# A change to a kernel

A Trainium2 kernel in raw Bass. Each change is traced through the code before it is run; then its result is given, and at the end why.

## The inputs

The reference program's inputs, by name, type and shape:

~~~text
x: float32 [16, 1024, 256]
adj: float32 [16, 1024, 1024]
L0_gnn_W1: float32 [5, 256, 512]
L0_gnn_b1: float32 [5, 512]
L0_gnn_W2: float32 [5, 512, 256]
L0_gnn_b2: float32 [5, 256]
L0_gnn_fusion_w: float32 [5]
L1_gnn_W: float32 [256, 256]
L1_gnn_bW: float32 [256]
L1_gnn_wai: float32 [1, 256]
L1_gnn_bai: float32 [1]
L1_gnn_waj: float32 [1, 256]
L1_gnn_baj: float32 [1]
L2_gnn_eps: float32 [1]
L2_gnn_W1: float32 [256, 512]
L2_gnn_b1: float32 [512]
L2_gnn_W2: float32 [512, 256]
L2_gnn_b2: float32 [256]
L3_gnn_epsilon: float32 []
L3_gnn_W1: float32 [256, 1024]
L3_gnn_b1: float32 [1024]
L3_gnn_rms_weight: float32 [1024]
L3_gnn_W2: float32 [1024, 256]
L3_gnn_b2: float32 [256]
~~~

## The kernel

This version passes the check below. Parts that the changes do not touch are left out, as marked.

~~~python
from contextlib import ExitStack
import concourse.bass as bass
from concourse import mybir
F32 = mybir.dt.float32
F32R = mybir.dt.float32r
ALU = mybir.AluOpType
ACT = mybir.ActivationFunctionType
AX = mybir.AxisListType
P = 128
GRAPHS, NODES, D = 16, 1024, 256
NT = NODES // P
DT = D // P
HALF = 512
CR = 2
HID2, HID3 = 512, 1024
HT2, HT3 = HID2 // P, HID3 // P
LN_EPS, RMS_EPS = 1e-5, 1e-6
SLOPE = 0.2
MASKED, SINK = -9.0e15, -1.0e9
L0_NODES, L0_HID = 25, 512
GROUP_RUNS = [[(0, 25)], [(0, 9)], [(0, 1), (9, 6)], [(6, 3), (12, 3)], [(3, 3), (9, 3)]]
NG = len(GROUP_RUNS)
PAD = 32
PER = P // PAD
T0 = GRAPHS // PER
def group_size(g):
    return sum(n for _, n in GROUP_RUNS[g])
def row(ap):
    return ap.rearrange("(a n) -> a n", a=1)
def adj_resnorm(nc, x, adj, L0_W1, L0_b1, L0_W2, L0_b2, L0_fusion_w, W, bW, wai, bai, waj, baj,
                eps2, L2_W1, L2_b1, L2_W2, L2_b2, eps3, L3_W1, L3_b1, rms_w, L3_W2, L3_b2, out):
    x_l0 = nc.dram_tensor("x_after_l0", (GRAPHS, L0_NODES, D), F32, kind="Internal").ap()
    with ExitStack() as ctx:
        def sb(name, shape, dt=F32, c=ctx):
            return c.enter_context(nc.sbuf_tensor(name, shape, dt))
        def sem(name):
            return ctx.enter_context(nc.semaphore(name))
        ident = sb("ident", [P, P])
        ones = sb("ones", [P, 2])
# ... lines 40 to 55 left out
        banks = [ctx.enter_context(nc.psum_tensor(f"bank{i}", [P, HALF], F32)) for i in range(8)]
# ... lines 57 to 64 left out
def prologue(nc, ctx, sem, banks, ident, ones, WT_hi, WT_lo, W12_hi, W12_lo, W13_hi, W13_lo,
# ... lines 66 to 69 left out
    ROWS = T0 * P
    KH = L0_HID // P
    with ExitStack() as pro:
        def sb(name, shape, dt=F32):
            return pro.enter_context(nc.sbuf_tensor(name, shape, dt))
# ... lines 75 to 94 left out
        AT = sb("AT", [P, NG, T0, P])
        XaT = [sb(f"XaT{g}", [P, DT, GRAPHS * group_size(g)]) for g in range(NG)]
        H1 = sb("H1", [P, 2, KH, T0 * PER, PAD])
        Z = sb("Z", [P, 2, T0, D])
# ... lines 99 to 120 left out
        with nc.Block() as block:
# ... lines 122 to 146 left out
                def column(dst, src):
                    act.dma_start(dst, src).then_inc(s_cload, 16)
# ... lines 149 to 196 left out
            @block.gpsimd
            def _(pool):
                nc.gpsimd.memset(A0[:, 0], 0.0).then_inc(s_zero, 1)
                nc.gpsimd.memset(X0[:], 0.0).then_inc(s_zero, 1)
                nc.gpsimd.memset(ident[:], 0.0).then_inc(s_ident, 1)
                nc.gpsimd.memset(ones[:], 1.0).then_inc(s_ident, 1)
                nc.gpsimd.memset(neg_half[:], -0.5).then_inc(s_ident, 1)
                pool.wait_ge(s_ident, 3)
                nc.gpsimd.affine_select(out=ident[:], in_=ident[:], compare_op=ALU.not_equal, fill=1.0, base=0,
                                        pattern=[[-1, P]], channel_multiplier=1).then_inc(s_ident, 1)
                nc.gpsimd.memset(H1[:], 0.0).then_inc(s_zero, 1)
                pool.wait_ge(s_deg, 1)
                nc.gpsimd.tensor_tensor(dtmp[:], dinv[:], neg_half[:], ALU.pow).then_inc(s_pow, 1)
                for i in range(NG * T0):
                    pool.wait_ge(s_or, i + 1)
                    if i >= T0:
                        pool.wait_ge(s_acc, i - T0 + 1)
                    nc.gpsimd.tensor_tensor(X0[:, i % T0, :], X0[:, i % T0, :], Or[:, i % 2, :],
                                            ALU.add).then_inc(s_acc, 1)
            @block.vector
            def _(dve):
                steps = [0]
                def step(ins):
                    steps[0] += 1
                    ins.then_inc(s_dve, 1)
                    dve.wait_ge(s_dve, steps[0])
# ... lines 223 to 243 left out
                step(nc.vector.tensor_scalar(deg0[:], deg[:], 0.0, None, ALU.is_equal))
                nc.vector.tensor_tensor(dinv[:], deg[:], deg0[:], ALU.add).then_inc(s_deg, 1)
                dve.wait_ge(s_pow, 1)
                step(nc.vector.tensor_scalar(deg0[:], deg0[:], -1.0, 1.0, ALU.mult, ALU.add))
# ... lines 248 to 260 left out
                def bank():
                    dve.wait_ge(s_mm, n[0] + 1)
                    n[0] += 1
                    return banks[(n[0] - 1) % 6]
# ... lines 265 to 271 left out
                src = bank()
                nc.vector.tensor_tensor(c_cols[:], src[:, 0:2], ba[:], ALU.add).then_inc(s_ev, 1)
                dve.wait_ge(s_fus, 1)
                step(nc.vector.reciprocal(fus_r[:], fus_s[:]))
# ... lines 276 to 389 left out
def layers(nc, sb, sem, banks, ident, ones, WT_hi, WT_lo, W12_hi, W12_lo, W13_hi, W13_lo,
# ... lines 391 to 397 left out
    a_hi, a_lo = sb("a_hi", [P, DT, HALF], F32R), sb("a_lo", [P, DT, HALF], F32R)
    hid = sb("hid", [P, HT3, HALF])
    scratch = sb("scratch", [P, NODES])
    sq = scratch[:].rearrange("p (i n) -> p i n", i=2)
# ... lines 402 to 409 left out
    ve, rstd = sb("ve", [P, 4, NT]), sb("rstd", [P, 4, NT])
    qi, qj = sb("qi", [P, NT]), sb("qj", [P, NT])
    ai, aj = sb("ai", [P, NT]), sb("aj", [P, NT])
    shift, floor = sb("shift", [P, NT]), sb("floor", [P, NT])
    top, neg_top = sb("top", [P, NT]), sb("neg_top", [P, NT])
    total, sink, sink_arg = sb("total", [P, NT]), sb("sink", [P, NT]), sb("sink_arg", [P, NT])
    den, rden, covered = sb("den", [P, NT]), sb("rden", [P, NT]), sb("covered", [P, NT])
    ms, rms = sb("ms", [P, 2, 4]), sb("rms", [P, 2, 4])
    held, held_pool = sb("held", [P, 9]), sb("held_pool", [P, 1])
    mvs = [mv0, mv, mv, mv3]
    agg_pair = [banks[0:2], banks[2:4]]
    hid_bank = banks[0:2]
    sum_bank, row_bank = banks[2], banks[3]
    turn_bank = banks[4:6]
    out_bank = banks[6:8]
    s_att_in = [sem(f"adj_rows_loaded{t}") for t in range(NT)]
    s_col_in = [sem(f"adj_cols_loaded{i}") for i in range(CR)]
    s_x_in = [sem(f"x_loaded{t}") for t in range(NT)]
    s_stored = [sem(f"out_stored{t}") for t in range(NT)]
    s_turned = [sem(f"turn_bank_written{i}") for i in range(2)]
    s_turn_hi = [sem(f"turn_bank_hi_taken{i}") for i in range(2)]
    s_turn_free = [sem(f"turn_bank_read{i}") for i in range(2)]
    s_agg, s_a_hi, s_a_lo = sem("agg_done"), sem("a_hi_ready"), sem("a_lo_ready")
    s_hid_mm, s_relu = sem("hidden_bank_written"), sem("hidden2_relu")
    s_sq, s_sq_sum = sem("hidden3_squared"), sem("squares_added")
    s_rms_sum, s_ms, s_rms, s_rms_row = sem("squares_summed"), sem("mean_square"), sem("rms_factor"), sem("rms_row")
    s_scaled, s_silu = sem("hidden_scaled"), sem("hidden_silu")
    s_out, s_res = sem("out_bank_written"), sem("residual_added")
# ... lines 438 to 443 left out
    s_mask, s_leaky, s_masked, s_top, s_exp = sem("mask"), sem("leaky"), sem("masked"), sem("row_tops"), sem("exps")
    s_sink_arg, s_sink, s_den0, s_rden, s_den = (sem("sink_arg"), sem("sink"), sem("den"), sem("rden"),
                                                 sem("denominators"))
    HALF_TILES = range(4)
    USES = 2 * NT + 1
    def turn_att_use(b, k):
        return b * USES + 1 + k
    def turn_aj_use(b):
        return b * USES
    def turn_col_use(b, k):
        return b * USES + 1 + NT + k
    def hi_use(b, k, col):
        return b * 2 * NT + (NT if col else 0) + k
    def agg_count(b, layer, h):
        return b * 6 + 2 * (layer - 1) + h + 1
    def out_count(b, layer, h, j):
        return b * 12 + 4 * (layer - 1) + 2 * h + j + 1
    def hid_count(b, layer, h, m):
        return b * 24 + (h * HT2 if layer == 2 else 2 * HT2 + h * HT3) + m + 1
    def hid3_count(b, h, m):
        return b * 2 * HT3 + h * HT3 + m + 1
    def half_count(b, h):
        return b * 2 + h + 1
    def x_count(b, norm, t):
        return b * 3 * NT + norm * NT + t + 1
    def tiles(h):
        return range(4 * h, 4 * h + 4)
    with nc.Block() as block:
# ... lines 472 to 480 left out
            def load_row(b, t):
                sp.dma_start(att[:, t, :], adj[b, t * P:(t + 1) * P, :]).then_inc(s_att_in[t], 16)
# ... lines 483 to 489 left out
            def store(b, t, buf):
                sp.wait_ge(s_y[3], b * NT + t + 1)
                sp.dma_start(out[b, t * P:(t + 1) * P, :], x_bufs[buf][:, t, :]).then_inc(s_stored[t], 16)
            def next_x(b, t, buf):
                sp.wait_ge(s_stored[t], (b - 1) * 16)
                load_x(b, t, buf)
            def graph(b, buf, first, last):
                load_col(b, 0, first)
                load_col(b, 1, first)
                if first:
                    sp.wait_ge(s_y[0], NT)
                if not first:
                    for t in tiles(0):
                        store(b - 1, t, 1 - buf)
                if not last:
                    for t in tiles(0):
                        if first:
                            load_x(b + 1, t, 1 - buf)
                        else:
                            next_x(b + 1, t, 1 - buf)
                    sp.wait_ge(s_turned[1], turn_att_use(b, NT - 1) + 1)
                    for t in range(4):
                        load_row(b + 1, t)
                if not first:
                    for t in tiles(1):
                        store(b - 1, t, 1 - buf)
                load_col(b, 2)
                if not last:
                    for t in tiles(1):
                        if first:
                            load_x(b + 1, t, 1 - buf)
                        else:
                            next_x(b + 1, t, 1 - buf)
                load_col(b, 3)
                for k in range(4, NT):
                    load_col(b, k)
                    if not last:
                        load_row(b + 1, k)
# ... lines 528 to 541 left out
        def _(pe):
            def turn_free(i, use):
                pe.wait_ge(s_turn_free[i], use)
            def turn_att(b, k):
                for i in range(2):
                    turn_free(i, turn_att_use(b, k))
                    if k == 0 and i == 0:
                        pe.wait_ge(s_exp, (b + 1) * NT)
                    for j in HALF_TILES:
                        mm = nc.tensor.transpose(turn_bank[i][:, j * P:(j + 1) * P],
                                                 att[:, 4 * i + j, k * P:(k + 1) * P], ident[:])
                    mm.then_inc(s_turned[i], 1)
            def turn_col(b, k):
                pe.wait_ge(s_diag, b * NT + k + 1)
                for i in range(2):
                    turn_free(i, turn_col_use(b, k))
                    for j in HALF_TILES:
                        mm = nc.tensor.transpose(turn_bank[i][:, j * P:(j + 1) * P],
                                                 adj_col[:, k % CR, 4 * i + j, :], ident[:])
                    mm.then_inc(s_turned[i], 1)
            def aj_rows(b, first):
                pe.wait_ge(s_aj, b + 1)
                for i in range(2):
                    if not first:
                        turn_free(i, turn_aj_use(b))
                    for j in HALF_TILES:
                        t = 4 * i + j
                        mm = nc.tensor.matmul(turn_bank[i][:, j * P:(j + 1) * P], aj[:, t:t + 1].to_broadcast([P, P]),
                                              ident[:], start=True, stop=True)
                    mm.then_inc(s_turned[i], 1)
            def turned(use):
                for i in range(2):
                    pe.wait_ge(s_turn_free[i], use + 1)
            def x_ready(b, layer, k):
                pe.wait_ge(s_x_lo, x_count(b, layer - 1, k))
            def agg_step(layer, k, h):
                cols = slice(h * HALF, (h + 1) * HALF)
                extra = layer == 2 and k // 4 == h
                for d in range(DT):
                    dst = agg_pair[h][d]
                    hi, lo = x_hi[:, k, d * P:(d + 1) * P], x_lo[:, k, d * P:(d + 1) * P]
                    done = k == NT - 1
                    nc.tensor.matmul(dst[:], hi, mt_hi[:, k, cols], start=k == 0, stop=False)
                    nc.tensor.matmul(dst[:], hi, mt_lo[:, k, cols], start=False, stop=False)
                    mm = nc.tensor.matmul(dst[:], lo, mt_hi[:, k, cols], start=False, stop=done and not extra)
                    if extra:
                        own = dst[:, (k % 4) * P:(k % 4 + 1) * P]
                        nc.tensor.matmul(own, hi, cI2_hi[:], start=False, stop=False)
                        nc.tensor.matmul(own, hi, cI2_lo[:], start=False, stop=False)
                        mm = nc.tensor.matmul(own, lo, cI2_hi[:], start=False, stop=done)
                if k == NT - 1:
                    mm.then_inc(s_agg, 1)
            def a_ready(b, layer, h):
                pe.wait_ge(s_a_lo, agg_count(b, layer, h))
            def out_free(b, layer, h, j):
                n = 4 * (layer - 1) + 2 * h + j
                pe.wait_ge(s_res, b * 12 + n - 1)
            def attention_out(b, h, first):
                a_ready(b, 1, h)
                for j in range(2):
                    if not (first and h == 0):
                        out_free(b, 1, h, j)
                    for t in range(2):
                        dst = out_bank[j][:, t * D:(t + 1) * D]
                        cols = slice((2 * j + t) * P, (2 * j + t + 1) * P)
                        for d in range(DT):
                            for n, (l, r) in enumerate(((a_hi, WT_hi), (a_hi, WT_lo), (a_lo, WT_hi))):
                                mm = nc.tensor.matmul(dst, l[:, d, cols], r[:, d, :], start=(d == 0 and n == 0),
                                                      stop=(d == DT - 1 and n == 2))
                    mm.then_inc(s_out, 1)
            def hidden_tile(b, layer, h, m):
                i = h * (HT2 if layer == 2 else HT3) + m
                if i >= 2:
                    if layer == 2:
                        pe.wait_ge(s_relu, b * 2 * HT2 + i - 1)
                    else:
                        pe.wait_ge(s_sq, b * 2 * HT3 + i - 1)
                w_hi, w_lo = (W12_hi, W12_lo) if layer == 2 else (W13_hi, W13_lo)
                cols = slice(m * P, (m + 1) * P)
                for d in range(DT):
                    for n, (l, r) in enumerate(((w_hi, a_hi), (w_hi, a_lo), (w_lo, a_hi))):
                        mm = nc.tensor.matmul(hid_bank[i % 2][:], l[:, d, cols], r[:, d, :], start=(d == 0 and n == 0),
                                              stop=(d == DT - 1 and n == 2))
                mm.then_inc(s_hid_mm, 1)
            def second_step(b, layer, h, m):
                W2, count = (W22, HT2) if layer == 2 else (W23, HT3)
                if m == 0:
                    for j in range(2):
                        out_free(b, layer, h, j)
                if layer == 2:
                    pe.wait_ge(s_relu, b * 2 * HT2 + h * HT2 + m + 1)
                    src = hid[:, h * HT2 + m, :]
                else:
                    pe.wait_ge(s_silu, hid3_count(b, h, m))
                    src = hid[:, m, :]
                for t in HALF_TILES:
                    mm = nc.tensor.matmul(out_bank[t // 2][:, t % 2 * D:(t % 2 + 1) * D], src[:, t * P:(t + 1) * P],
                                          W2[:, m, :], start=(m == 0 and t % 2 == 0), stop=(m == count - 1 and t % 2 == 1))
                    if m == count - 1 and t % 2 == 1:
                        mm.then_inc(s_out, 1)
            def rms_sum(b, h):
                pe.wait_ge(s_sq_sum, b * 2 * (HT3 - 1) + (h + 1) * (HT3 - 1))
                if h == 0:
                    a_ready(b, 3, 1)
                for j in HALF_TILES:
                    mm = nc.tensor.matmul(sum_bank[:, j:j + 1], sq_sum[:, j * P:(j + 1) * P], ones[:, 0:1],
                                          start=True, stop=True)
                mm.then_inc(s_rms_sum, 1)
            def rms_row(b, h):
                pe.wait_ge(s_rms, half_count(b, h))
                if h == 1:
                    pe.wait_ge(s_scaled, hid3_count(b, 0, HT3 - 1))
                for j in HALF_TILES:
                    mm = nc.tensor.matmul(row_bank[:, j * P:(j + 1) * P],
                                          rms[:, h, j:j + 1].to_broadcast([P, P]), ident[:], start=True, stop=True)
                mm.then_inc(s_rms_row, 1)
            def graph(b, first, last):
                for k in range(NT):
                    if k == 0 and not first:
                        pe.wait_ge(s_sq, b * 2 * HT3)
                    x_ready(b, 1, k)
                    turned(turn_att_use(b, k))
                    agg_step(1, k, 0)
                    if not first and k == 1:
                        rms_sum(b - 1, 1)
                    if not first and k == 3:
                        rms_row(b - 1, 1)
                if not first:
                    for m in range(HT3):
                        second_step(b - 1, 3, 1, m)
                for k in range(4):
                    agg_step(1, k, 1)
                attention_out(b, 0, first)
                for k in range(4, NT):
                    agg_step(1, k, 1)
                turn_col(b, 0)
                turn_col(b, 1)
                attention_out(b, 1, first)
                turn_col(b, 2)
                for k in range(NT - 2):
                    turned(turn_col_use(b, k))
                    x_ready(b, 2, k)
                    for h in range(2):
                        agg_step(2, k, h)
                    if k + 3 < NT:
                        turn_col(b, k + 3)
                for h in range(2):
                    for k in range(NT - 2, NT):
                        turned(turn_col_use(b, k))
                        x_ready(b, 2, k)
                        agg_step(2, k, h)
                if not last:
                    aj_rows(b + 1, False)
                for h in range(2):
                    a_ready(b, 2, h)
                    for m in range(HT2):
                        hidden_tile(b, 2, h, m)
                    for m in range(HT2):
                        second_step(b, 2, h, m)
                for k in range(4):
                    x_ready(b, 3, k)
                    for h in range(2):
                        agg_step(3, k, h)
                for h in range(2):
                    for k in range(4, NT):
                        x_ready(b, 3, k)
                        agg_step(3, k, h)
                a_ready(b, 3, 0)
                for m in range(HT3):
                    hidden_tile(b, 3, 0, m)
                if not last:
                    turn_att(b + 1, 0)
                    turn_att(b + 1, 1)
                rms_sum(b, 0)
                if not last:
                    turn_att(b + 1, 2)
                rms_row(b, 0)
                a_ready(b, 3, 1)
                for m in range(HT3):
                    second_step(b, 3, 0, m)
                    hidden_tile(b, 3, 1, m)
                    if not last and m < 5:
                        turn_att(b + 1, m + 3)
            aj_rows(0, True)
            for k in range(NT):
                turn_att(0, k)
            graph(0, True, False)
            with pe.Fori(0, GRAPHS // 2 - 1) as j:
                graph(j * 2 + 1, False, False)
                graph(j * 2 + 2, False, False)
            graph(GRAPHS - 1, False, True)
            rms_sum(GRAPHS - 1, 1)
            rms_row(GRAPHS - 1, 1)
            for m in range(HT3):
                second_step(GRAPHS - 1, 3, 1, m)
        @block.scalar
        def _(act):
            def turn_hi(b, k, col):
                use = turn_col_use(b, k) if col else turn_att_use(b, k)
                for i in range(2):
                    act.wait_ge(s_turned[i], use + 1)
                    nc.scalar.activation(mt_hi[:, k, i * HALF:(i + 1) * HALF], turn_bank[i][:], ACT.Copy)\
                      .then_inc(s_turn_hi[i], 1)
            def agg_hi(b, layer, h):
                act.wait_ge(s_agg, agg_count(b, layer, h))
                if h == 1:
                    used, count = {1: (s_out, out_count(b, 1, 0, 1)), 2: (s_hid_mm, hid_count(b, 2, 0, HT2 - 1)),
                                   3: (s_hid_mm, hid_count(b, 3, 0, HT3 - 1))}[layer]
                    act.wait_ge(used, count)
                for d in range(DT):
                    ins = nc.scalar.activation(a_hi[:, d, :], agg_pair[h][d][:], ACT.Copy)
                ins.then_inc(s_a_hi, 1)
            def x_high(b, norm, t, buf):
                act.wait_ge(s_y[norm], b * NT + t + 1)
                nc.scalar.activation(x_hi[:, t, :], x_bufs[buf][:, t, :], ACT.Copy).then_inc(s_x_hi, 1)
            def exp(b, t):
                act.wait_ge(s_top, b * NT + t + 1)
                nc.scalar.activation(att[:, t, :], att[:, t, :], ACT.Exp, bias=neg_top[:, t:t + 1],
                                     accum_out=total[:, t:t + 1]).then_inc(s_exp, 1)
            def sink_exp(b):
                act.wait_ge(s_sink_arg, b + 1)
                nc.scalar.activation(sink[:], sink_arg[:], ACT.Exp).then_inc(s_sink, 1)
            def relu(b, h, m):
                act.wait_ge(s_hid_mm, hid_count(b, 2, h, m))
                nc.scalar.activation(hid[:, h * HT2 + m, :], hid_bank[m % 2][:], ACT.Relu,
                                     bias=b12[:, m:m + 1]).then_inc(s_relu, 1)
            def square(b, h, m):
                act.wait_ge(s_hid_mm, hid_count(b, 3, h, m))
                src = hid_bank[m % 2][:]
                nc.scalar.activation(hid[:, m, :], src, ACT.Identity, bias=b13[:, m:m + 1])
                if m == 0:
                    dst = sq_sum[:]
                else:
                    if m >= 3:
                        act.wait_ge(s_sq_sum, b * 2 * (HT3 - 1) + h * (HT3 - 1) + m - 2)
                    elif h == 1:
                        act.wait_ge(s_sq_sum, b * 2 * (HT3 - 1) + HT3 - 1)
                    dst = sq[:, m % 2, :]
                nc.scalar.activation(dst, src, ACT.Square, bias=b13[:, m:m + 1]).then_inc(s_sq, 1)
            def silu(b, h, m):
                act.wait_ge(s_scaled, hid3_count(b, h, m))
                h_m = hid[:, m, :]
                nc.scalar.activation(h_m, h_m, ACT.Silu).then_inc(s_silu, 1)
            def graph(b, buf, first, last):
                if not first:
                    for m in range(HT3):
                        silu(b - 1, 1, m)
                agg_hi(b, 1, 0)
                for t in tiles(0):
                    x_high(b, 1, t, buf)
                agg_hi(b, 1, 1)
                turn_hi(b, 0, True)
                turn_hi(b, 1, True)
                turn_hi(b, 2, True)
                turn_hi(b, 3, True)
                x_high(b, 1, 4, buf)
                x_high(b, 1, 5, buf)
                turn_hi(b, 4, True)
                x_high(b, 1, 6, buf)
                x_high(b, 1, 7, buf)
                for k in range(5, NT):
                    turn_hi(b, k, True)
                agg_hi(b, 2, 0)
                for m in range(HT2):
                    relu(b, 0, m)
                agg_hi(b, 2, 1)
                if not last:
                    exp(b + 1, 0)
                    exp(b + 1, 1)
                for m in range(HT2):
                    relu(b, 1, m)
                for t in tiles(0):
                    x_high(b, 2, t, buf)
                if not last:
                    exp(b + 1, 2)
                    exp(b + 1, 3)
                for t in tiles(1):
                    x_high(b, 2, t, buf)
                if not last:
                    for t in range(4, NT):
                        exp(b + 1, t)
                    sink_exp(b + 1)
                agg_hi(b, 3, 0)
                for m in range(HT3):
                    square(b, 0, m)
                agg_hi(b, 3, 1)
                if not last:
                    turn_hi(b + 1, 0, False)
                    turn_hi(b + 1, 1, False)
                    turn_hi(b + 1, 2, False)
                for m in range(HT3):
                    silu(b, 0, m)
                    square(b, 1, m)
                    if not last and m < 5:
                        turn_hi(b + 1, m + 3, False)
                    if not last:
                        x_high(b + 1, 0, m, 1 - buf)
            for t in range(NT):
                exp(0, t)
            sink_exp(0)
            for k in range(NT):
                x_high(0, 0, k, 0)
                turn_hi(0, k, False)
            graph(0, 0, True, False)
            with act.Fori(0, GRAPHS // 2 - 1) as j:
                graph(j * 2 + 1, 1, False, False)
                graph(j * 2 + 2, 0, False, False)
            graph(GRAPHS - 1, 1, False, True)
            for m in range(HT3):
                silu(GRAPHS - 1, 1, m)
        @block.gpsimd
        def _(pool):
            def rstd_of(b, norm, h):
                pool.wait_ge(s_var[norm], half_count(b, h))
                own = slice(4 * h, 4 * h + 4)
                nc.gpsimd.tensor_tensor(rstd[:, norm, own], ve[:, norm, own], neg_half[:, 0:4], ALU.pow)\
                  .then_inc(s_rstd[norm], 1)
            def x_low(b, norm, t, buf):
                pool.wait_ge(s_x_hi, x_count(b, norm, t))
                nc.gpsimd.tensor_tensor(x_lo[:, t, :], x_bufs[buf][:, t, :], x_hi[:, t, :].bitcast(F32),
                                        ALU.subtract).then_inc(s_x_lo, 1)
            def add_bias(b, norm, t, buf):
                own = x_bufs[buf][:, t, :]
                bias = (b22_row if norm == 1 else b23_row)[:]
                nc.gpsimd.tensor_tensor(own, own, bias, ALU.add).then_inc(s_bias[norm], 1)
            def cover_bias(t):
                nc.gpsimd.tensor_scalar(bias_tmp[:, t % 2, :], bW_row[:], covered[:, t:t + 1], None, ALU.mult)\
                  .then_inc(s_cov, 1)
            def add_covered_biases(b, buf):
                pool.wait_ge(s_den, b + 1)
                nc.gpsimd.tensor_tensor(held_pool[:], ones[:, 0:1], ones[:, 1:2], ALU.add)
                cover_bias(0)
                cover_bias(1)
                for t in range(NT):
                    own = x_bufs[buf][:, t, :]
                    pool.wait_ge(s_cov, b * NT + t + 1)
                    if t > 0:
                        pool.wait_ge(s_bias[0], b * NT + t)
                    nc.gpsimd.tensor_tensor(own, own, bias_tmp[:, t % 2, :], ALU.add).then_inc(s_bias[0], 1)
                    if 1 <= t < NT - 1:
                        cover_bias(t + 1)
            def diagonal(b, k):
                uses = len(range(k % CR, NT, CR))
                pool.wait_ge(s_col_in[k % CR], b * 16 * uses + 16 * (k // CR + 1))
                own = adj_col[:, k % CR, k, :]
                nc.gpsimd.tensor_tensor(own, own, cI3[:], ALU.add).then_inc(s_diag, 1)
            def add_square(b, h, m):
                n = b * 2 * (HT3 - 1) + h * (HT3 - 1) + m
                pool.wait_ge(s_sq, hid3_count(b, h, m))
                if m >= 2:
                    pool.wait_ge(s_sq_sum, n - 1)
                nc.gpsimd.tensor_tensor(sq_sum[:], sq_sum[:], sq[:, m % 2, :], ALU.add).then_inc(s_sq_sum, 1)
            def rms_of(b, h):
                pool.wait_ge(s_ms, half_count(b, h))
                nc.gpsimd.tensor_tensor(rms[:, h, :], ms[:, h, :], neg_half[:, 0:4], ALU.pow).then_inc(s_rms, 1)
            def graph(b, buf, first, last):
                if not first:
                    rms_of(b - 1, 1)
                    rstd_of(b - 1, 3, 0)
                diagonal(b, 0)
                diagonal(b, 1)
                if not last:
                    rstd_of(b + 1, 0, 0)
                if not first:
                    rstd_of(b - 1, 3, 1)
                rstd_of(b, 1, 0)
                for t in tiles(0):
                    x_low(b, 1, t, buf)
                diagonal(b, 2)
                rstd_of(b, 1, 1)
                diagonal(b, 3)
                for t in tiles(1):
                    x_low(b, 1, t, buf)
                    if t < 7:
                        diagonal(b, t)
                diagonal(b, 7)
                for t in range(NT):
                    add_bias(b, 1, t, buf)
                if not last:
                    rstd_of(b + 1, 0, 1)
                rstd_of(b, 2, 0)
                for t in tiles(0):
                    x_low(b, 2, t, buf)
                    add_bias(b, 2, t, buf)
                rstd_of(b, 2, 1)
                for t in tiles(1):
                    x_low(b, 2, t, buf)
                for t in tiles(1):
                    add_bias(b, 2, t, buf)
                for m in range(1, HT3):
                    add_square(b, 0, m)
                rms_of(b, 0)
                for m in range(HT3):
                    if m >= 1:
                        add_square(b, 1, m)
                    if not last:
                        x_low(b + 1, 0, m, 1 - buf)
                if not last:
                    add_covered_biases(b + 1, 1 - buf)
            for h in range(2):
                rstd_of(0, 0, h)
            for t in range(NT):
                x_low(0, 0, t, 0)
            add_covered_biases(0, 0)
            graph(0, 0, True, False)
            with pool.Fori(0, GRAPHS // 2 - 1) as j:
                graph(j * 2 + 1, 1, False, False)
                graph(j * 2 + 2, 0, False, False)
            graph(GRAPHS - 1, 1, False, True)
            rms_of(GRAPHS - 1, 1)
            rstd_of(GRAPHS - 1, 3, 0)
            rstd_of(GRAPHS - 1, 3, 1)
        @block.vector
        def _(dve):
            def hold(place):
                nc.vector.tensor_copy(held[:, place:place + 1], ones[:, 0:1])
            def turn_lo(b, k, col):
                use = hi_use(b, k, col)
                for i in range(2):
                    dve.wait_ge(s_turn_hi[i], use + 1)
                    cols = slice(i * HALF, (i + 1) * HALF)
                    nc.vector.tensor_tensor(mt_lo[:, k, cols], turn_bank[i][:], mt_hi[:, k, cols].bitcast(F32),
                                            ALU.subtract).then_inc(s_turn_free[i], 1)
            def aj_copy(b):
                for i in range(2):
                    dve.wait_ge(s_turned[i], turn_aj_use(b) + 1)
                    cols = slice(i * HALF, (i + 1) * HALF)
                    nc.vector.tensor_copy(aj_row[:, cols], turn_bank[i][:])
                    nc.vector.tensor_scalar(aj_row2[:, cols], turn_bank[i][:], SLOPE, None, ALU.mult)\
                      .then_inc(s_turn_free[i], 1)
            def agg_lo(b, layer, h):
                dve.wait_ge(s_a_hi, agg_count(b, layer, h))
                for d in range(DT):
                    ins = nc.vector.tensor_tensor(a_lo[:, d, :], agg_pair[h][d][:], a_hi[:, d, :].bitcast(F32),
                                                  ALU.subtract)
                ins.then_inc(s_a_lo, 1)
            def residual(b, layer, h, buf):
                x_res = x_bufs[buf]
                for j in range(2):
                    t = 4 * h + 2 * j
                    dve.wait_ge(s_out, out_count(b, layer, h, j))
                    dve.wait_ge(s_bias[layer - 1], b * NT + t + 2)
                    if layer == 1:
                        for i in range(2):
                            ins = nc.vector.scalar_tensor_tensor(
                                out=x_res[:, t + i, :], in0=out_bank[j][:, i * D:(i + 1) * D],
                                scalar=rden[:, t + i:t + i + 1], in1=x_res[:, t + i, :], op0=ALU.mult, op1=ALU.add)
                    else:
                        own = x_res[:, t:t + 2, :].rearrange("p t n -> p (t n)")
                        ins = nc.vector.tensor_tensor(own, out_bank[j][:], own, ALU.add)
                    ins.then_inc(s_res, 1)
            def statistics(b, layer, h, buf):
                mv, stats = mvs[layer], stat0 if layer == 0 else stat
                if layer == 0:
                    for t in tiles(h):
                        dve.wait_ge(s_x_in[t], b * (32 if t == 0 else 16) + (32 if t == 0 else 16))
                else:
                    dve.wait_ge(s_res, out_count(b, layer, h, 1))
                for t in tiles(h):
                    ins = nc.vector.bn_stats(stats[:, t % 4, :], x_bufs[buf][:, t, :])
                ins.then_inc(s_stats[layer], 1)
                dve.wait_ge(s_stats[layer], half_count(b, h))
                hold(2 * layer + h)
                for t in tiles(h):
                    ins = nc.vector.bn_aggr(mv[:, t, :], stats[:, t % 4, :])
                ins.then_inc(s_aggr[layer], 1)
                dve.wait_ge(s_aggr[layer], half_count(b, h))
                own = slice(4 * h, 4 * h + 4)
                nc.vector.tensor_scalar(ve[:, layer, own], mv[:, own, 1], LN_EPS, None, ALU.add).then_inc(s_var[layer], 1)
            def normalize(b, layer, h, buf):
                mv = mvs[layer]
                dve.wait_ge(s_rstd[layer], half_count(b, h))
                for t in tiles(h):
                    own = x_bufs[buf][:, t, :]
                    nc.vector.tensor_scalar(own, own, mv[:, t, 0:1], rstd[:, layer, t:t + 1],
                                            ALU.subtract, ALU.mult).then_inc(s_y[layer], 1)
# ... lines 1018 to 1025 left out
            def attention_columns(b):
                nc.vector.tensor_scalar(aj[:], qj[:], c_cols[:, 1:2], None, ALU.add).then_inc(s_aj, 1)
                nc.vector.tensor_scalar(ai[:], qi[:], c_cols[:, 0:1], None, ALU.add).then_inc(s_ai, 1)
                dve.wait_ge(s_ai, b + 1)
                nc.vector.tensor_scalar(shift[:], ai[:], SLOPE - 1.0, None, ALU.mult)
                nc.vector.tensor_scalar(floor[:], ai[:], -1.0, SINK, ALU.mult, ALU.add).then_inc(s_shift, 1)
            def scores(b, t):
                dve.wait_ge(s_att_in[t], (b + 1) * 16)
                own = att[:, t, :]
                if t == 0:
                    dve.wait_ge(s_shift, b + 1)
                    for i in range(2):
                        dve.wait_ge(s_turn_free[i], turn_aj_use(b) + 1)
                if t > 0:
                    dve.wait_ge(s_masked, b * NT + t)
                nc.vector.tensor_scalar(neg_mask[:], own, 0.0, MASKED, ALU.is_le, ALU.mult).then_inc(s_mask, 1)
                dve.wait_ge(s_mask, b * NT + t + 1)
                nc.vector.scalar_tensor_tensor(out=own, in0=aj_row2[:], scalar=shift[:, t:t + 1],
                                               in1=aj_row[:], op0=ALU.add, op1=ALU.max).then_inc(s_leaky, 1)
                dve.wait_ge(s_leaky, b * NT + t + 1)
                if t == 0:
                    hold(8)
                else:
                    negated_top(b, t - 1)
                nc.vector.tensor_tensor_reduce(out=own, in0=own, in1=neg_mask[:], scale=1.0, scalar=-3.0e38,
                                               op0=ALU.add, op1=ALU.max, accum_out=top[:, t:t + 1]).then_inc(s_masked, 1)
                if t == NT - 1:
                    negated_top(b, t)
            def negated_top(b, t):
                dve.wait_ge(s_masked, b * NT + t + 1)
                nc.vector.tensor_scalar(neg_top[:, t:t + 1], top[:, t:t + 1], floor[:, t:t + 1], -1.0,
                                        ALU.max, ALU.mult).then_inc(s_top, 1)
            def denominators(b):
                dve.wait_ge(s_top, (b + 1) * NT)
                nc.vector.tensor_tensor(sink_arg[:], floor[:], neg_top[:], ALU.add).then_inc(s_sink_arg, 1)
                dve.wait_ge(s_exp, (b + 1) * NT)
                dve.wait_ge(s_sink, b + 1)
                nc.vector.tensor_tensor(den[:], total[:], sink[:], ALU.add).then_inc(s_den0, 1)
                dve.wait_ge(s_den0, b + 1)
                nc.vector.reciprocal(rden[:], den[:]).then_inc(s_rden, 1)
                dve.wait_ge(s_rden, b + 1)
                nc.vector.tensor_tensor(covered[:], total[:], rden[:], ALU.mult).then_inc(s_den, 1)
            def mean_square(b, h):
                dve.wait_ge(s_rms_sum, half_count(b, h))
                nc.vector.tensor_scalar(ms[:, h, :], sum_bank[:, 0:4], 1.0 / HID3, RMS_EPS, ALU.mult, ALU.add)\
                  .then_inc(s_ms, 1)
            def scale_hidden(b, h, m):
                if m == 0:
                    dve.wait_ge(s_rms_row, half_count(b, h))
                h_m = hid[:, m, :]
                nc.vector.scalar_tensor_tensor(out=h_m, in0=h_m, scalar=rms_col[:, m:m + 1], in1=row_bank[:],
                                               op0=ALU.mult, op1=ALU.mult).then_inc(s_scaled, 1)
            def graph(b, buf, first, last):
                if not first:
                    residual(b - 1, 3, 0, 1 - buf)
                    mean_square(b - 1, 1)
                    statistics(b - 1, 3, 0, 1 - buf)
                    for m in range(4):
                        scale_hidden(b - 1, 1, m)
                    normalize(b - 1, 3, 0, 1 - buf)
                    for m in range(4, HT3):
                        scale_hidden(b - 1, 1, m)
                agg_lo(b, 1, 0)
                if not last:
                    statistics(b + 1, 0, 0, 1 - buf)
                    normalize(b + 1, 0, 0, 1 - buf)
                    attention_sums(b + 1, 0, 1 - buf)
                if not first:
                    residual(b - 1, 3, 1, 1 - buf)
                    statistics(b - 1, 3, 1, 1 - buf)
                residual(b, 1, 0, buf)
                statistics(b, 1, 0, buf)
                if not first:
                    normalize(b - 1, 3, 1, 1 - buf)
                normalize(b, 1, 0, buf)
                agg_lo(b, 1, 1)
                turn_lo(b, 0, True)
                turn_lo(b, 1, True)
                residual(b, 1, 1, buf)
                statistics(b, 1, 1, buf)
                turn_lo(b, 2, True)
                turn_lo(b, 3, True)
                normalize(b, 1, 1, buf)
                turn_lo(b, 4, True)
                turn_lo(b, 5, True)
                if not last:
                    statistics(b + 1, 0, 1, 1 - buf)
                turn_lo(b, 6, True)
                if not last:
                    normalize(b + 1, 0, 1, 1 - buf)
                turn_lo(b, 7, True)
                if not last:
                    attention_sums(b + 1, 1, 1 - buf)
                    attention_columns(b + 1)
                agg_lo(b, 2, 0)
                if not last:
                    aj_copy(b + 1)
                    scores(b + 1, 0)
                    scores(b + 1, 1)
                agg_lo(b, 2, 1)
                if not last:
                    scores(b + 1, 2)
                residual(b, 2, 0, buf)
                statistics(b, 2, 0, buf)
                if not last:
                    scores(b + 1, 3)
                normalize(b, 2, 0, buf)
                if not last:
                    scores(b + 1, 4)
                residual(b, 2, 1, buf)
                statistics(b, 2, 1, buf)
                normalize(b, 2, 1, buf)
                if not last:
                    for t in range(5, NT):
                        scores(b + 1, t)
                    denominators(b + 1)
                agg_lo(b, 3, 0)
                agg_lo(b, 3, 1)
                if not last:
                    turn_lo(b + 1, 0, False)
                    turn_lo(b + 1, 1, False)
                mean_square(b, 0)
                if not last:
                    turn_lo(b + 1, 2, False)
                for m in range(HT3):
                    scale_hidden(b, 0, m)
                    if not last and 1 <= m < 6:
                        turn_lo(b + 1, m + 2, False)
            for h in range(2):
                statistics(0, 0, h, 0)
            for h in range(2):
                normalize(0, 0, h, 0)
            for h in range(2):
                attention_sums(0, h, 0)
            attention_columns(0)
            aj_copy(0)
            for t in range(NT):
                scores(0, t)
            denominators(0)
            for k in range(NT):
                turn_lo(0, k, False)
            graph(0, 0, True, False)
            with dve.Fori(0, GRAPHS // 2 - 1) as j:
# ... lines 1169 to 1171 left out
            residual(GRAPHS - 1, 3, 0, 1)
            mean_square(GRAPHS - 1, 1)
            statistics(GRAPHS - 1, 3, 0, 1)
            normalize(GRAPHS - 1, 3, 0, 1)
            for m in range(HT3):
                scale_hidden(GRAPHS - 1, 1, m)
            residual(GRAPHS - 1, 3, 1, 1)
            statistics(GRAPHS - 1, 3, 1, 1)
            normalize(GRAPHS - 1, 3, 1, 1)
_INS = ['x', 'adj', 'L0_gnn_W1', 'L0_gnn_b1', 'L0_gnn_W2', 'L0_gnn_b2', 'L0_gnn_fusion_w', 'L1_gnn_W',
        'L1_gnn_bW', 'L1_gnn_wai', 'L1_gnn_bai', 'L1_gnn_waj', 'L1_gnn_baj', 'L2_gnn_eps', 'L2_gnn_W1',
        'L2_gnn_b1', 'L2_gnn_W2', 'L2_gnn_b2', 'L3_gnn_epsilon', 'L3_gnn_W1', 'L3_gnn_b1',
        'L3_gnn_rms_weight', 'L3_gnn_W2', 'L3_gnn_b2']
def kernel(**inputs):
# ... lines 1186 to 1191 left out
    for name in _INS:
# ... lines 1193 to 1196 left out
        args.append(nc.dram_tensor(f"in_{name}", a.shape, _mybir.dt.from_np(a.dtype), kind="ExternalInput").ap())
    out = nc.dram_tensor("out", (GRAPHS, NODES, D), F32, kind="ExternalOutput").ap()
# ... lines 1199 to 1202 left out
~~~

## The check

Each version is built for the chip and then run in the instruction-level simulator with its race detector on. The run must end, and the outputs must be finite and agree with the reference within bounds. A version can fail by a data race, a semaphore race, a deadlock, NaN or inf, wrong values, a read of memory that it has not written, or a refusal by the build. The simulator fills memory that was never written with NaN and refuses most reads of bytes that still belong to an earlier tile. The race detector takes semaphore waits and drains, with what follows from them, as order. Queue order serves between TensorE's matmuls and transposes, except in the row-tile case below; on another engine it does not order a compute instruction's write after an earlier compute instruction's read, whatever the distance. It also counts as data races, when nothing orders them, two engines on one PSUM bank and 32-partition quadrant, reads included; two matmuls from different row tiles of one tiling mode into one bank and quadrant; and two Pool instructions in which different Q7 cores both read or both write the same 16 partitions, the cores being counted from each operand's start partition. A wait on an engine's compute instruction covers its earlier compute instructions. Most reads of SBUF or PSUM bytes last written under another tensor's name are refused, padding included.

## Change 1, to the kernel above

~~~diff
--- before.py
+++ after.py
@@ -419,7 +419,7 @@
     mvs = [mv0, mv, mv, mv3]
     agg_pair = [banks[0:2], banks[2:4]]
     hid_bank = banks[0:2]
-    sum_bank, row_bank = banks[2], banks[3]
+    sum_bank, row_bank = banks[6], banks[3]
     turn_bank = banks[4:6]
     out_bank = banks[6:8]
     s_att_in = [sem(f"adj_rows_loaded{t}") for t in range(NT)]
@@ -641,15 +641,16 @@
                         mm.then_inc(s_out, 1)
             def rms_sum(b, h):
                 pe.wait_ge(s_sq_sum, b * 2 * (HT3 - 1) + (h + 1) * (HT3 - 1))
-                if h == 0:
-                    a_ready(b, 3, 1)
+                out_free(b, 3, h, 0)
                 for j in HALF_TILES:
                     mm = nc.tensor.matmul(sum_bank[:, j:j + 1], sq_sum[:, j * P:(j + 1) * P], ones[:, 0:1],
                                           start=True, stop=True)
                 mm.then_inc(s_rms_sum, 1)
             def rms_row(b, h):
                 pe.wait_ge(s_rms, half_count(b, h))
-                if h == 1:
+                if h == 0:
+                    a_ready(b, 3, 1)
+                else:
                     pe.wait_ge(s_scaled, hid3_count(b, 0, HT3 - 1))
                 for j in HALF_TILES:
                     mm = nc.tensor.matmul(row_bank[:, j * P:(j + 1) * P],
@@ -672,19 +673,22 @@
                 for k in range(4):
                     agg_step(1, k, 1)
                 attention_out(b, 0, first)
-                for k in range(4, NT):
-                    agg_step(1, k, 1)
+                agg_step(1, 4, 1)
                 turn_col(b, 0)
+                agg_step(1, 5, 1)
+                agg_step(1, 6, 1)
                 turn_col(b, 1)
+                agg_step(1, 7, 1)
+                turn_col(b, 2)
                 attention_out(b, 1, first)
-                turn_col(b, 2)
+                turn_col(b, 3)
                 for k in range(NT - 2):
                     turned(turn_col_use(b, k))
                     x_ready(b, 2, k)
                     for h in range(2):
                         agg_step(2, k, h)
-                    if k + 3 < NT:
-                        turn_col(b, k + 3)
+                    if k + 4 < NT:
+                        turn_col(b, k + 4)
                 for h in range(2):
                     for k in range(NT - 2, NT):
                         turned(turn_col_use(b, k))
@@ -702,26 +706,28 @@
                     x_ready(b, 3, k)
                     for h in range(2):
                         agg_step(3, k, h)
-                for h in range(2):
-                    for k in range(4, NT):
-                        x_ready(b, 3, k)
-                        agg_step(3, k, h)
+                for k in range(4, NT):
+                    x_ready(b, 3, k)
+                    agg_step(3, k, 0)
+                for k in range(4, 6):
+                    agg_step(3, k, 1)
                 a_ready(b, 3, 0)
                 for m in range(HT3):
                     hidden_tile(b, 3, 0, m)
+                for k in range(6, NT):
+                    agg_step(3, k, 1)
+                rms_sum(b, 0)
                 if not last:
                     turn_att(b + 1, 0)
                     turn_att(b + 1, 1)
-                rms_sum(b, 0)
+                rms_row(b, 0)
                 if not last:
                     turn_att(b + 1, 2)
-                rms_row(b, 0)
-                a_ready(b, 3, 1)
                 for m in range(HT3):
                     second_step(b, 3, 0, m)
                     hidden_tile(b, 3, 1, m)
-                    if not last and m < 5:
-                        turn_att(b + 1, m + 3)
+                    if not last and m >= 3:
+                        turn_att(b + 1, m)
             aj_rows(0, True)
             for k in range(NT):
                 turn_att(0, k)
@@ -787,11 +793,11 @@
                     for m in range(HT3):
                         silu(b - 1, 1, m)
                 agg_hi(b, 1, 0)
+                turn_hi(b, 0, True)
+                turn_hi(b, 1, True)
                 for t in tiles(0):
                     x_high(b, 1, t, buf)
                 agg_hi(b, 1, 1)
-                turn_hi(b, 0, True)
-                turn_hi(b, 1, True)
                 turn_hi(b, 2, True)
                 turn_hi(b, 3, True)
                 x_high(b, 1, 4, buf)
@@ -818,10 +824,12 @@
                 for t in tiles(1):
                     x_high(b, 2, t, buf)
                 if not last:
-                    for t in range(4, NT):
+                    for t in range(4, NT - 1):
                         exp(b + 1, t)
+                agg_hi(b, 3, 0)
+                if not last:
+                    exp(b + 1, NT - 1)
                     sink_exp(b + 1)
-                agg_hi(b, 3, 0)
                 for m in range(HT3):
                     square(b, 0, m)
                 agg_hi(b, 3, 1)
@@ -829,12 +837,15 @@
                     turn_hi(b + 1, 0, False)
                     turn_hi(b + 1, 1, False)
                     turn_hi(b + 1, 2, False)
+                silu(b, 0, 0)
+                silu(b, 0, 1)
                 for m in range(HT3):
-                    silu(b, 0, m)
+                    if m + 2 < HT3:
+                        silu(b, 0, m + 2)
                     square(b, 1, m)
-                    if not last and m < 5:
-                        turn_hi(b + 1, m + 3, False)
                     if not last:
+                        if m >= 3:
+                            turn_hi(b + 1, m, False)
                         x_high(b + 1, 0, m, 1 - buf)
             for t in range(NT):
                 exp(0, t)
@@ -867,12 +878,13 @@
             def cover_bias(t):
                 nc.gpsimd.tensor_scalar(bias_tmp[:, t % 2, :], bW_row[:], covered[:, t:t + 1], None, ALU.mult)\
                   .then_inc(s_cov, 1)
-            def add_covered_biases(b, buf):
-                pool.wait_ge(s_den, b + 1)
-                nc.gpsimd.tensor_tensor(held_pool[:], ones[:, 0:1], ones[:, 1:2], ALU.add)
-                cover_bias(0)
-                cover_bias(1)
-                for t in range(NT):
+            def add_covered_biases(b, buf, h):
+                if h == 0:
+                    pool.wait_ge(s_den, b + 1)
+                    nc.gpsimd.tensor_tensor(held_pool[:], ones[:, 0:1], ones[:, 1:2], ALU.add)
+                    cover_bias(0)
+                    cover_bias(1)
+                for t in tiles(h):
                     own = x_bufs[buf][:, t, :]
                     pool.wait_ge(s_cov, b * NT + t + 1)
                     if t > 0:
@@ -900,8 +912,10 @@
                     rstd_of(b - 1, 3, 0)
                 diagonal(b, 0)
                 diagonal(b, 1)
+                add_covered_biases(b, buf, 0)
                 if not last:
                     rstd_of(b + 1, 0, 0)
+                add_covered_biases(b, buf, 1)
                 if not first:
                     rstd_of(b - 1, 3, 1)
                 rstd_of(b, 1, 0)
@@ -934,15 +948,14 @@
                 for m in range(HT3):
                     if m >= 1:
                         add_square(b, 1, m)
-                    if not last:
+                    if not last and m < NT - 1:
                         x_low(b + 1, 0, m, 1 - buf)
                 if not last:
-                    add_covered_biases(b + 1, 1 - buf)
+                    x_low(b + 1, 0, NT - 1, 1 - buf)
             for h in range(2):
                 rstd_of(0, 0, h)
             for t in range(NT):
                 x_low(0, 0, t, 0)
-            add_covered_biases(0, 0)
             graph(0, 0, True, False)
             with pool.Fori(0, GRAPHS // 2 - 1) as j:
                 graph(j * 2 + 1, 1, False, False)
@@ -1095,15 +1108,15 @@
                     statistics(b - 1, 3, 1, 1 - buf)
                 residual(b, 1, 0, buf)
                 statistics(b, 1, 0, buf)
+                turn_lo(b, 0, True)
+                normalize(b, 1, 0, buf)
                 if not first:
                     normalize(b - 1, 3, 1, 1 - buf)
-                normalize(b, 1, 0, buf)
+                turn_lo(b, 1, True)
                 agg_lo(b, 1, 1)
-                turn_lo(b, 0, True)
-                turn_lo(b, 1, True)
+                turn_lo(b, 2, True)
                 residual(b, 1, 1, buf)
                 statistics(b, 1, 1, buf)
-                turn_lo(b, 2, True)
                 turn_lo(b, 3, True)
                 normalize(b, 1, 1, buf)
                 turn_lo(b, 4, True)
@@ -1121,36 +1134,39 @@
                 if not last:
                     aj_copy(b + 1)
                     scores(b + 1, 0)
+                agg_lo(b, 2, 1)
+                if not last:
                     scores(b + 1, 1)
-                agg_lo(b, 2, 1)
-                if not last:
                     scores(b + 1, 2)
                 residual(b, 2, 0, buf)
                 statistics(b, 2, 0, buf)
+                normalize(b, 2, 0, buf)
                 if not last:
                     scores(b + 1, 3)
-                normalize(b, 2, 0, buf)
-                if not last:
-                    scores(b + 1, 4)
                 residual(b, 2, 1, buf)
                 statistics(b, 2, 1, buf)
                 normalize(b, 2, 1, buf)
                 if not last:
-                    for t in range(5, NT):
+                    for t in range(4, NT - 1):
                         scores(b + 1, t)
+                agg_lo(b, 3, 0)
+                if not last:
+                    scores(b + 1, NT - 1)
                     denominators(b + 1)
-                agg_lo(b, 3, 0)
+                mean_square(b, 0)
                 agg_lo(b, 3, 1)
                 if not last:
                     turn_lo(b + 1, 0, False)
                     turn_lo(b + 1, 1, False)
-                mean_square(b, 0)
-                if not last:
-                    turn_lo(b + 1, 2, False)
                 for m in range(HT3):
                     scale_hidden(b, 0, m)
-                    if not last and 1 <= m < 6:
-                        turn_lo(b + 1, m + 2, False)
+                    if not last and m == 1:
+                        turn_lo(b + 1, 2, False)
+                    if not last and m >= 5:
+                        turn_lo(b + 1, m - 2, False)
+                if not last:
+                    for k in range(6, NT):
+                        turn_lo(b + 1, k, False)
             for h in range(2):
                 statistics(0, 0, h, 0)
             for h in range(2):
~~~

### Trace

**Step 1. The hunks, in order.**
- `sum_bank` moves from `banks[2]` to `banks[6]`, which is `out_bank[0]`.
- `rms_sum` waits on `out_free(b, 3, h, 0)`. `a_ready(b, 3, 1)` moves to `rms_row` for h == 0.
- PE layer 1/2: `turn_col(b, 0..3)` are interleaved earlier (banks 4, 5; `s_turned`, `s_diag`, `s_turn_free`), and the lookahead becomes k + 4.
- PE layer 3: `agg_step(3, 6..7, 1)` comes after the hidden tiles, `rms_sum` before `turn_att`, and `turn_att` k = 3..7 at m = 3..7.
- ACT: `turn_hi(b, 0/1, True)` come earlier. `agg_hi(b, 3, 0)` now sits between `exp(b+1, 6)` and `exp(b+1, 7)`. `silu` runs two ahead, and late `turn_hi` shift.
- Pool: `add_covered_biases` is split in halves and moved to the start of `graph` (`s_den`, `s_cov`, `s_bias[0]`, `bias_tmp`).
- DVE: `turn_lo` calls are reordered, `scores` are redistributed, and `agg_lo(b, 3, 0)` now sits between `scores(b+1, 6)` and `scores(b+1, 7)`. `mean_square(b, 0)` comes before `agg_lo(b, 3, 1)`.

**Step 2. Is bank 6 free for `rms_sum`?** For h = 0, n = 8, so the wait is `s_res >= 12b + 7`. The prior use of bank 6 is layer 2, h = 1, j = 0, whose residual is number 4 + 2 + 0 + 1 = 7. For h = 1, n = 10 and the wait is 12b + 9, the j = 0 residual of layer 3, h = 0. Afterwards `second_step` overwrites the bank, but `rms_row` precedes it on PE and waits for `s_rms`, which comes from `rms_of`, which waits for `s_ms` from `mean_square`. The read is therefore done. The Trainium skill's PSUM page says that `first_mm` clears the written bits of the whole bank. `second_step` opens with its own start at t % 2 == 0, m == 0, so leftover bits in columns 0..3 are harmless. Bank 6 is sound.

**Step 3. `row_bank` = bank 3 against layer 3 aggregation.** `rms_row(b, 0)` now waits `a_ready(b, 3, 1)`, so `agg_lo` has read bank 3 first. `hidden_tile(b, 3, 1, m)` follows in PE order and inherits the wait. `sq_sum` is rewritten by `square(b, 1, 0)`, gated by `s_hid_mm` of a tile issued after `rms_sum(b, 0)`.

**Step 4. Early `turn_col`: are `mt_hi`, `mt_lo` slots free?** `turn_hi(b, 0, True)` waits for `turn_col(b, 0)`, issued after `agg_step(1, 4, 1)`, so slot 0 has been read by both halves. Slots 1 and 2 follow later steps, and slot 3 comes after k = 7. A matmul finishes in program order, so `s_turned` covers these reads.

**Step 5. Does the early chain lock up?** For b = 0: `turn_col(0, 1)` needs `turn_lo(0, 0, True)`, which is after `residual(0, 1, 0)` and needs `attention_out(0, 0)`, issued earlier on PE. `turn_col(0, 2)` needs `turn_lo(0, 1)`, behind `normalize(0, 1, 0)`, and `diagonal(0, 2)`, behind `x_low(0, 1, 0..3)`. ACT issues those `x_high` calls after `turn_hi(0, 1)`, whose `turn_col(0, 1)` is already issued. `turn_col(0, 3)` needs `diagonal(0, 3)`, behind `rstd_of(0, 1, 1)`, which needs `attention_out(0, 1)`, issued before it. `turn_lo(0, 2)` precedes that residual. The chain runs through. The waits inside `load_col` are left out and are not guessed.

**Step 6. Moved covered biases.** In the first half `cover_bias` runs for 0, 1, then 2, 3, 4 at t = 1..3. The second half starts at t = 4 and needs `s_cov >= 5`, which holds. The t = 4..6 trips cover 5, 6, 7. `s_bias[0]` reaches 8 per graph. The x tiles are written after `s_cov` waits, which cover the earlier `x_low` reads on Pool, and `s_den` covers the DVE reads. `residual(b, 1, 0)` waits `s_bias[0] >= 8b + 2`. DVE does not need that increment before producing `s_den`, so no cycle arises here.

**Step 7. Redistributed scores around layer 2.** The important fact is in `scores`: it calls `negated_top(b, t - 1)`, and only `if t == NT - 1` does it also call `negated_top(b, t)`. So `s_top` for tile t arises inside `scores(t + 1)`. With b = 0 the next graph is 1 and `s_top` starts at 8. `scores(1, 0)` adds nothing; `scores(1, 1)` gives 9; `scores(1, 2)` gives 10. ACT `exp(1, 0)` needs 9 and `exp(1, 1)` needs 10. Both come before `residual(0, 2, 0)` on DVE, so `relu(0, 1, m)` is reached. `exp(1, 2)` needs 11, from `scores(1, 3)`. `exp(1, 3)` needs 12, from `scores(1, 4)`, which follows `normalize(0, 2, 1)`. That normalize needs `second_step(0, 2, 1)`, fed by relus already issued, and `rstd_of(0, 2, 1)`, behind `x_low(0, 2, 0..3)`, whose `x_high` precede `exp(1, 2)`. This part progresses.

**Step 8. The layer 3 boundary. Does `exp(b+1, 6)` get its top before `agg_hi(b, 3, 0)`?**
ACT order: `for t in range(4, NT - 1): exp(b + 1, t)`, thus t = 4, 5, 6, then `agg_hi(b, 3, 0)`, then `exp(b + 1, NT - 1)`.
DVE order: `for t in range(4, NT - 1): scores(b + 1, t)`, thus 4, 5, 6, then `agg_lo(b, 3, 0)`, then `scores(b + 1, NT - 1)`.
At b = 0: `scores(1, 4)` makes `s_top` 12, `scores(1, 5)` makes 13, `scores(1, 6)` makes 14. ACT `exp(1, 4)` needs 1*8 + 5 = 13, `exp(1, 5)` needs 14, and `exp(1, 6)` needs 15. The fifteenth increment is `negated_top(1, 6)`, inside `scores(1, 7)`.
DVE meanwhile is in `agg_lo(0, 3, 0)`: `dve.wait_ge(s_a_hi, agg_count(0, 3, 0))` = 0 + 4 + 0 + 1 = 5. `s_a_hi` stands at 4 after `agg_hi(0, 2, 1)`. The fifth increment comes from `agg_hi(0, 3, 0)`, queued on ACT behind `exp(1, 6)`.
So ACT waits for `s_top >= 15` from DVE, and DVE waits for `s_a_hi >= 5` from ACT.

**Step 9. Can anything else break the cycle?** `s_top` is incremented only in `negated_top` and `s_a_hi` only in `agg_hi`. Both engines issue in order, and the waits sit in their own streams. Graph 0 is called with `last` False, so both branches run. In the earlier version `agg_lo(b, 3, 0)` followed every `scores` and `denominators`, and ACT did all exps first, so the pairing worked. The new split misses that the tops lag one tile behind.

**Step 10. Remaining places.** `silu(b, 0, m + 2)` overwrites the `hid` tile scaled by DVE, gated by `s_scaled`, and `square(b, 1, m)` overwrites `hid[:, m, :]` only after `hidden_tile(b, 3, 1, m)`, which follows `second_step(b, 3, 0, m)` on PE. The late `turn_lo` calls lie beyond the stall in graph 0. Nothing found before the stall produces a race or bad data.

**Step 11. Weighing.** The cycle in step 8 depends on no timing and is met in graph 0, before any third-layer hidden tile. The forecast is a hang: ACT at `exp(1, 6)`, DVE at `agg_lo(0, 3, 0)`, with PE then stuck at `a_ready(0, 3, 0)`.

Verdict before the run: it deadlocks (chance of passing: 2 in 100).

### Result

The version deadlocked.

~~~text
DeadlockException: Deadlock detected!
simulate(): machine quiescent with 55 timeline(s) still parked — deadlock:
  core 0 I-10224: parked on SemWait { wait: SyncWait { sync_type: semaphore, id: 184, ant_name: Some("normed_l3"), wait_mode: sem_ge_reg, wait_value: None, wait_reg: Some("SP_tmp_957") }, receive_overhead_ns: 0 }
  core 0 I-2191: parked on SemWait { wait: SyncWait { sync_type: semaphore, id: 152, ant_name: Some("a_lo_ready"), wait_mode: sem_ge_imm, wait_value: Some(5), wait_reg: None }, receive_overhead_ns: 29 }
~~~

## Trying a fix

Step 8 found this cycle. The shown `a_lo_ready` 5 is PE's `a_ready(0, 3, 0)`; `normed_l3` is SP's later store; 53 parked timelines are cut. ACT must run `agg_hi(b, 3, 0)` before `exp(b + 1, 6)`, preserving DVE's new split; the earlier exp/score pairs hold.

~~~diff
--- before.py
+++ after.py
@@ -825,8 +825,9 @@
                     x_high(b, 2, t, buf)
                 if not last:
-                    for t in range(4, NT - 1):
+                    for t in range(4, NT - 2):
                         exp(b + 1, t)
                 agg_hi(b, 3, 0)
                 if not last:
+                    exp(b + 1, NT - 2)
                     exp(b + 1, NT - 1)
                     sink_exp(b + 1)
~~~

Before `agg_hi(0, 3, 0)` ACT now needs only `s_top` 14, which `scores(1, 6)` supplies. `agg_lo(0, 3, 0)` then proceeds, and `scores(1, 7)` supplies 15 and 16. Both late exps still precede `sink_exp` and every square, so counts and scratch reuse keep their order. The main risk is a hidden fault in the later `silu` and `turn_lo` interleaving or in left-out load waits; the printed chains there progress. Chance of passing: 84 in 100.

The patched version passed the check.

The pass confirms that the cycle is cured; no chip ran it. It gives up only running `exp(b + 1, 6)` before `agg_hi(b, 3, 0)`. "ACT must run" is too strong: publishing `negated_top(b + 1, 6)` before `agg_lo(b, 3, 0)`, and not again in `scores(b + 1, 7)`, would also supply the top with DVE's split kept. Tying `normed_l3` to `store` rests on a left-out semaphore definition, so it is likely.

## Why change 1 failed

The deciding rule comes from the code: `scores(b, t)` publishes the previous tile's top, and only the last tile also publishes its own. In the first kernel every score, and so the final two tops, came before `agg_lo(b, 3, 0)`.

A chip would be harmed too: the Trainium skill's "Debugging Trainium Hangs" page counts unsatisfiable semaphore waits among the usual causes of a hang. No chip run was made.

The trace in hindsight. The forecast was right, and steps 8 and 9 decided it; both hold. Step 5 left the waits inside `load_col` open. The patched version's pass, with the rest of change 1 still in it, shows that they do not block the new order in the simulator. It also agrees with what steps 2 and 6 found for bank 6 and the covered biases, though no run tested those hunks alone.

To carry over. When work on two in-order engines is split around a handshake between them, recount which iteration actually emits each semaphore increment. A producer that publishes one tile late lets the consumer run one tile fewer before the handshake.
